# A change to a kernel

A Trainium2 kernel in raw Bass. Each change is traced through the code before it is run; then its result is given, and at the end why.

## The inputs

From the reference program:

~~~python
kernel_name = 'mk_hybrid_d4_jaxref_r8_be2e78'
~~~

The reference program's inputs, by name, type and shape:

~~~text
L0_attn_a_x: float32 [8, 256, 128]
L0_attn_a_in_proj_w: float32 [128, 512]
L0_attn_a_conv_w: float32 [256, 1, 4]
L0_attn_a_conv_b: float32 [256]
L0_attn_a_x_proj_w: float32 [256, 96]
L0_attn_a_dt_proj_w: float32 [64, 256]
L0_attn_a_dt_proj_b: float32 [256]
L0_attn_a_A_log: float32 [256, 16]
L0_attn_a_D: float32 [256]
L0_attn_a_out_proj_w: float32 [256, 128]
L0_attn_b_ln_g: float32 [128]
L0_attn_b_ln_b: float32 [128]
L0_attn_b_Wq: float32 [128, 128]
L0_attn_b_bq: float32 [128]
L0_attn_b_Wk: float32 [128, 128]
L0_attn_b_bk: float32 [128]
L0_attn_b_Wv: float32 [128, 128]
L0_attn_b_bv: float32 [128]
L0_ffn_gate_wi: float32 [128, 512]
L0_ffn_gate_bi: float32 [512]
L0_ffn_gate_wo: float32 [512, 128]
L0_ffn_gate_bo: float32 [128]
L0_ffn_exp_wi: float32 [8, 128, 512]
L0_ffn_exp_bi: float32 [8, 512]
L0_ffn_exp_wo: float32 [8, 512, 128]
L0_ffn_exp_bo: float32 [8, 128]
L1_attn_a_Wq: float32 [1024, 128]
L1_attn_a_bq: float32 [1024]
L1_attn_a_Wk: float32 [1024, 128]
L1_attn_a_bk: float32 [1024]
L1_attn_a_Wv: float32 [1024, 128]
L1_attn_a_bv: float32 [1024]
L1_attn_a_cqw: float32 [1024, 4]
L1_attn_a_cqb: float32 [1024]
L1_attn_a_ckw: float32 [1024, 4]
L1_attn_a_ckb: float32 [1024]
L1_attn_a_cvw: float32 [1024, 4]
L1_attn_a_cvb: float32 [1024]
L1_attn_a_Wo: float32 [128, 1024]
L1_attn_a_bo: float32 [128]
L1_attn_b_q_w: float32 [128, 128]
L1_attn_b_k_w: float32 [128, 128]
L1_attn_b_v_w: float32 [128, 128]
L1_attn_b_b_w: float32 [4, 128]
L1_attn_b_q_cw: float32 [128, 4]
L1_attn_b_k_cw: float32 [128, 4]
L1_attn_b_v_cw: float32 [128, 4]
L1_attn_b_fir_short_w: float32 [4, 32, 5]
L1_attn_b_fir_long_w: float32 [4, 32, 64]
L1_attn_b_mlp1_w: float32 [128, 144]
L1_attn_b_mlp1_b: float32 [128]
L1_attn_b_mlp2_w: float32 [4, 128]
L1_attn_b_mlp2_b: float32 [4]
L1_attn_b_logit_temp: float32 [1]
L1_attn_b_conv_res_logit: float32 [4]
L1_attn_b_norm_w: float32 [32]
L1_attn_b_o_w: float32 [128, 128]
L1_ffn_W_r: float32 [128, 128]
L1_ffn_W_k: float32 [128, 128]
L1_ffn_W_v: float32 [128, 128]
L1_ffn_mu_r: float32 [128]
L1_ffn_mu_k: float32 [128]
L2_attn_a_w_in: float32 [128, 256]
L2_attn_a_b_in: float32 [256]
L2_attn_a_w_gate: float32 [128, 256]
L2_attn_a_b_gate: float32 [256]
L2_attn_a_A: float32 [256, 16, 16]
L2_attn_a_B_ssm: float32 [256, 16]
L2_attn_a_C_ssm: float32 [256, 16]
L2_attn_a_w_out: float32 [256, 128]
L2_attn_a_b_out: float32 [128]
L2_attn_b_weight_qkv: float32 [128, 384]
L2_attn_b_out_w: float32 [128, 128]
L2_attn_b_out_b: float32 [128]
L2_ffn_W: float32 [128, 128]
L2_ffn_b: float32 [128]
L2_ffn_lora_down: float32 [4, 100]
L2_ffn_lora_up: float32 [50, 4]
L2_ffn_down_aux: float32 [100, 128]
L2_ffn_up_aux: float32 [128, 50]
L3_attn_a_W_q: float32 [128, 128]
L3_attn_a_b_q: float32 [128]
L3_attn_a_W_k: float32 [128, 128]
L3_attn_a_b_k: float32 [128]
L3_attn_a_W_v: float32 [128, 128]
L3_attn_a_b_v: float32 [128]
L3_attn_a_W_o: float32 [128, 128]
L3_attn_a_b_o: float32 [128]
L3_attn_b_w_qkv: float32 [384, 128]
L3_attn_b_w_out: float32 [128, 128]
L3_ffn_w1_w: float32 [512, 128]
L3_ffn_w1_s: float32 [512]
L3_ffn_w2_w: float32 [512, 128]
L3_ffn_w2_s: float32 [512]
L3_ffn_h1_w: float32 [512, 512]
L3_ffn_h1_s: float32 [512]
L3_ffn_h2_w: float32 [512, 512]
L3_ffn_h2_s: float32 [512]
L3_ffn_w3_w: float32 [128, 512]
L3_ffn_w3_s: float32 [128]
~~~

## The kernel

This version passes the check below. Parts that the changes do not touch are left out, as marked.

~~~python
from contextlib import ExitStack
import numpy as np
import concourse.bass as bass
from concourse import mybir
F32 = mybir.dt.float32
F16 = mybir.dt.float16
BF16 = mybir.dt.bfloat16
ALU = mybir.AluOpType
ACT = mybir.ActivationFunctionType
X = mybir.AxisListType.X
P = 128
BATCHES = 8
T = 256
SEQS = 2
TOK = SEQS * T
NT = TOK // P
PASSES = BATCHES // SEQS
TPS = T // P
TILES = BATCHES * TPS
BANK = 512
class Named(dict):
    def __getattr__(self, name):
        return self[name]
# ... lines 24 to 35 left out
    def then_inc(self, signal, by=1):
        self.lane.weave.raised(self.lane, signal, self.ins, by, self.at)
        return self
EXP_AND_LN = "natural_log_exp_and_others"
FUNCTION_SETS = {
    ACT.Exp: EXP_AND_LN, ACT.Ln: EXP_AND_LN, ACT.Sqrt: 3, ACT.Silu: 18, ACT.Gelu: 10, ACT.Gelu_apprx_tanh: 11,
# ... lines 42 to 55 left out
class Lane:
# ... lines 57 to 63 left out
    def wait_ge(self, signal, n):
        return signal, n
# ... lines 66 to 81 left out
    def activation(self, out, a, func, **kw):
        cost = 0.19 + columns(out) / 960
        table = FUNCTION_SETS.get(func)
        if table is not None and table != self.engine.table:
            self.engine.table = table
            cost += 1.3
            if table is EXP_AND_LN:
                self.real.preload_act_table_set(EXP_AND_LN)
        return self.sent(self.real.activation(out, a, func, **kw), cost)
    def vector(self, ins, n):
        if self.engine.name == "POOL":
            return self.sent(ins, 0.12 + n / 400, 0.1)
        return self.sent(ins, 0.16 + n / 960)
    def tensor_tensor(self, out, a, b, op):
        return self.vector(self.real.tensor_tensor(out, a, b, op), columns(out))
    def tensor_scalar(self, out, a, p, q, *ops):
        return self.vector(self.real.tensor_scalar(out, a, p, q, *ops), columns(out))
# ... lines 99 to 114 left out
    def memset(self, out, value):
        return self.vector(self.real.memset(out, value), columns(out) // 2)
# ... lines 117 to 121 left out
class Weave:
    def __init__(self, nc):
        self.nc = nc
        self.engines = {name: Engine(name, real) for name, real in (
            ("PE", nc.tensor), ("ACT", nc.scalar), ("DVE", nc.vector), ("POOL", nc.gpsimd), ("SP", nc.sync))}
# ... lines 127 to 163 left out
    def run(self):
        while True:
            best = None
            for e in self.engines.values():
                for lane in e.lanes:
                    if lane.over:
                        continue
                    ready = 0.0 if lane.asked is None else lane.asked[0].when(lane.asked[1])
                    if ready is None:
                        continue
                    key = (max(ready, e.free), lane.rank == BEHIND, ready, lane.rank)
                    if best is None or key < best[0]:
                        best = key, lane
            if best is None:
                break
            self.advance(best[1])
        left = [(l.engine.name, l.rank, l.asked[0].name, l.asked[1], len(l.asked[0].times))
                for e in self.engines.values() for l in e.lanes if not l.over]
        assert not left, left
        return max(e.free for e in self.engines.values())
# ... lines 184 to 194 left out
class Arena:
# ... lines 196 to 206 left out
    def many(self, **shapes):
        return Named({k: self.place(*((s, F32) if not isinstance(s, tuple) else s), name=k)
                      for k, s in shapes.items()})
class Layer:
    def __init__(self, m, names):
# ... lines 212 to 214 left out
        self.s = Named({q.name: q for q in self.signals})
        self.programs = {}
    def run(self, **programs):
        self.programs = programs
        return self
# ... lines 220 to 242 left out
NORM = "stats moments shifted rstd centred turned xT "
def normalize(m, st, L, a, x, tok, moved, bank=0, gamma=None, beta=None, when=None, group=None):
    s = L.s
    b = a.many(stats=[P, NT, 6], moments=[P, NT, 2], shifted=[P, NT], rstd=[P, NT])
    before = st.xs
    def vector(ve):
# ... lines 249 to 252 left out
            if before:
                yield ve.wait_ge(st.x_done, before)
        else:
            yield ve.wait_ge(*when)
        for t in range(NT):
            ve.bn_stats(b.stats[:, t, :], x[:, t, :]).then_inc(s.stats)
        for t in range(NT):
            yield ve.wait_ge(s.stats, t + 1)
            ve.bn_aggr(b.moments[:, t, :], b.stats[:, t, :]).then_inc(s.moments)
        yield ve.wait_ge(s.rstd, 1)
# ... lines 263 to 279 stand in the diff
            act.activation(moved, src, ACT.Copy).then_inc(s.xT)
# ... lines 281 to 287 stand in the diff
    L = Layer(m, NORM + "projected copied gated cleared convolved active low_made low_copied stepped pick thrice bc "
              "absolute decayed logged rectified delta rate dx b_spread c_spread c_copied blank decay drive state part "
              "added skipped output projected_out summed")
    s = L.s
    a = Arena(m, st.first, st.size)
    n_ = normalize(m, st, L, a, x, st.tok[:, :, :], st.xT[:, :])
    b = a.many(gate=[P, ED, TOK], xs=[P, ED, TOK], bc=([96, TOK], BF16), pick=([96, 2 * N], BF16),
               rate=[P, ED * N], delta=[P, ED, TOK], dx=[P, ED, TOK])
    first, then = Arena(m, a.at, a.end - a.at), Arena(m, a.at, a.end - a.at)
    c_ = first.many(conv_in=[P, ED, SEQS, 3 + T], soft=[P, ED, TOK], low=[RANK, TOK], bc_rest=[96, TOK],
                    bc_mid=([96, TOK], BF16), thrice=[P, ED, 3 * 2 * N])
    d = then.many(c_rows=[P, 2, TOK], decay=[P, ED, 2, TOK], state=[P, 2, ED, TOK],
                  part=[P, 3, TOK])
# ... lines 301 to 352 left out
    def scalar(act):
# ... lines 354 to 367 left out
        for c in range(ED):
            yield act.wait_ge(s.stepped, c + 1)
            act.activation(c_.soft[:, c, :], st.ps(2 + c), ACT.Abs,
                           bias=w.dt_bias[:, c:c + 1]).then_inc(s.absolute)
        for c in range(ED):
            yield act.wait_ge(s.absolute, c + 1)
            act.activation(c_.soft[:, c, :], c_.soft[:, c, :], ACT.Exp, scale=-1.0).then_inc(s.decayed)
        act.activation(b.rate[:, :], w.A_log, ACT.Exp).then_inc(s.decayed)
        for c in range(ED):
            yield act.wait_ge(s.decayed, c + 1)
            act.activation(c_.soft[:, c, :], c_.soft[:, c, :], ACT.Ln, bias=1.0).then_inc(s.logged)
# ... lines 379 to 382 left out
        for n in range(N):
            for c in range(ED):
                if n >= 2:
                    yield act.wait_ge(s.state, ED * (n - 2) + c + 1)
                act.activation(inner(d.decay[:, c, n % 2, :]), inner(b.delta[:, c, :]), ACT.Exp,
                               scale=b.rate[:, N * c + n:N * c + n + 1]).then_inc(s.decay)
# ... lines 389 to 392 left out
    def vector(ve):
# ... lines 394 to 434 left out
                if n >= 2:
                    yield ve.wait_ge(s.part, ED * (n - 2) + c + 1)
                ve.tensor_tensor_scan(d.state[:, n % 2, c, :], d.decay[:, c, n % 2, :],
                                      drive[:, c, :], 0.0, ALU.mult, ALU.add).then_inc(s.state)
        for c in range(ED):
            yield ve.wait_ge(s.added, ED * (N - 1) + c + 1)
            ve.scalar_tensor_tensor(y[:, c, :], b.xs[:, c, :], w.D[:, c:c + 1], st.ps(2 + c),
                                    ALU.mult, ALU.add).then_inc(s.skipped)
            yield ve.wait_ge(s.skipped, c + 1)
            ve.tensor_tensor(y[:, c, :], y[:, c, :], b.gate[:, c, :], ALU.mult).then_inc(s.output)
# ... lines 445 to 451 stand in the diff
        yield po.wait_ge(m.load["l0a"], 16)
        for c in range(ED):
            po.tensor_copy(c_.thrice[:, c, :].rearrange("p (r n) -> p r n", r=3),
                           w.x_proj[:, c * 96 + RANK:c * 96 + 96].unsqueeze(1)
                           .to_broadcast([P, 3, 2 * N])).then_inc(s.thrice)
        yield po.wait_ge(s.dx, ED)
        po.memset(d.decay[:, :, :, 0:TOK:T], 0.0).then_inc(s.blank)
        for n in range(N):
            yield po.wait_ge(s.c_copied, n + 1)
            for c in range(ED):
                k = ED * n + c
                yield po.wait_ge(s.state, k + 1)
                if k >= 3:
                    yield po.wait_ge(s.added, k - 2)
                po.tensor_tensor(d.part[:, k % 3, :], d.state[:, n % 2, c, :], d.c_rows[:, n % 2, :],
                                 ALU.mult).then_inc(s.part)
    st.xs += 1
    return L.run(PE=tensor, ACT=scalar, DVE=vector, POOL=pool)
SELU_ALPHA = 1.6732632423543772848170429916717
SELU_SCALE = 1.0507009873554804934193349852946
def experts(m, st, x):
# ... lines 473 to 477 left out
    L = Layer(m, NORM + "up grown fell hidden down logits top both share weight scaled combined turned_w "
              "turned_copied bias summed")
    s = L.s
    a = Arena(m, st.first, st.size)
    n_ = normalize(m, st, L, a, x, st.tok[:, :, :], st.xT[:, :])
    b = a.many(grown=[P, RING, TOK], hidden=[P, FC, TOK], logits=[P, NT, P], top=[P, NT, 8], both=[P, NT],
               weight=[P, NT, E], scaled=[P, NT, E], turned=[E, TOK])
    def tensor(pe):
# ... lines 486 to 516 left out
        mm.then_inc(s.bias)
    def scalar(act):
        yield from n_.scalar(act)
        yield act.wait_ge(m.selu_ready, 3)
        for k in range(UNITS):
# ... lines 522 to 524 left out
            act.activation(b.grown[:, k % RING, :], st.ps(k % 2), ACT.Exp,
                           bias=m.bias_grown[:, k:k + 1]).then_inc(s.grown)
        yield act.wait_ge(s.turned_w, 1)
        act.activation(b.turned[:, :], st.ps(0)[0:E, :], ACT.Copy).then_inc(s.turned_copied)
    def vector(ve):
# ... lines 530 to 573 left out
            yield from selu(k)
            if k + 1 < UNITS:
                yield from fall(k + 1)
            e, f = divmod(k, FC)
            if f == 1 and e == 1:
                yield from gate()
            if f == 1 and e >= 2:
                yield from combine(e - 1)
        yield from combine(NETS - 1)
        yield ve.wait_ge(s.combined, NT * E)
# ... lines 584 to 590 stand in the diff
    G = NT * H
    L = Layer(m, NORM + "inner_stats inner_moments inner_shifted inner_rstd inner_centred inner_turned inner_xT "
              "q k v k_bias k_inverse q_bias peak q_low q_exp total q_share kpeak k_exp k_share turned_k turned_q kt qt "
              "v_done mixed mix_done out summed")
    s = L.s
    a = Arena(m, st.first, st.size)
    outer = normalize(m, st, L, a, x, st.tok[:, :, :], st.xT[:, :])
    inner_ = Named(s=Named({k: s["inner_" + k] for k in NORM.split()}))
    b = a.many(inner=[P, NT, P], q=[P, NT, P], peak=[P, G], total=[P, G], k=[P, TOK], kpeak=[P, SEQS],
               ksum=[P, SEQS], kt=[P, NT, P], v=[P, NT, P], qT=[P, TOK], mix=[P, SEQS, P])
    tok, xT = st.tok, st.xT
    n_ = normalize(m, st, inner_, a, tok[:, :, :], b.inner[:, :, :], xT[:, :], bank=1, gamma=w.ln_g, beta=w.ln_b,
                   when=(s.centred, NT), group="l0b")
    heads = lambda q: q.rearrange("p t (h d) -> p (t h) d", d=D)
    spread = lambda q: q.unsqueeze(2).to_broadcast([P, G, D])
    def tensor(pe):
# ... lines 607 to 624 left out
        yield pe.wait_ge(s.kt, 1)
        yield pe.wait_ge(s.v_done, 1)
        for q in range(SEQS):
            for h in range(TPS):
                mm = pe.matmul(st.tiles(1)[:, q, :], b.kt[:, q * TPS + h, :], b.v[:, q * TPS + h, :],
                               start=(h == 0), stop=(h == TPS - 1))
        mm.then_inc(s.mixed)
        yield pe.wait_ge(s.mix_done, 1)
        yield pe.wait_ge(s.qt, 1)
        for t in range(NT):
# ... lines 635 to 640 stand in the diff
            r = slice(q * T, (q + 1) * T)
            act.activation(b.k[:, r], st.ps(1)[:, r], ACT.Exp, bias=b.kpeak[:, q:q + 1],
                           accum_out=b.ksum[:, q:q + 1]).then_inc(s.k_exp)
        yield act.wait_ge(s.q_low, 1)
        act.activation(b.q[:, :, :], b.q[:, :, :], ACT.Exp).then_inc(s.q_exp)
        yield act.wait_ge(s.turned_k, 1)
        act.activation(b.kt[:, :, :], st.tiles(3), ACT.Copy).then_inc(s.kt)
        yield act.wait_ge(s.turned_q, 1)
        act.activation(b.qT[:, :], st.ps(0), ACT.Copy).then_inc(s.qt)
    def vector(ve):
        yield from outer.vector(ve)
# ... lines 652 to 676 left out
        ve.tensor_reduce(b.total[:, :], heads(b.q[:, :, :]), X, ALU.add).then_inc(s.total)
        yield ve.wait_ge(s.total, 1)
        ve.reciprocal(b.total[:, :], b.total[:, :]).then_inc(s.total)
        yield ve.wait_ge(s.total, 2)
        ve.tensor_tensor(heads(b.q[:, :, :]), heads(b.q[:, :, :]), spread(b.total[:, :]), ALU.mult
                         ).then_inc(s.q_share)
        yield ve.wait_ge(s.mixed, 1)
        ve.tensor_tensor(b.mix[:, :, :], st.tiles(1)[:, 0:SEQS, :],
                         m.heads8.unsqueeze(1).to_broadcast([P, SEQS, P]), ALU.mult).then_inc(s.mix_done)
        ve.tensor_tensor(x, x, tok[:, :, :], ALU.add).then_inc(s.summed)
# ... lines 687 to 697 stand in the diff
    WINDOW = 64
    NEAR = P + WINDOW
    KEYS = NEAR + P
    TURN = 64
    RING = 2
    L = Layer(m, NORM + "cleared projected copied begun convolved squared fill_q fill_k fill_v root_log root "
              "k_log k_root v_copied cosed sined rotated scaled scores exps mixed inverse normed out kept "
              "back biased summed")
    s = L.s
    a = Arena(m, st.first, st.size)
    n_ = normalize(m, st, L, a, x, st.tok[:, :, :], st.xT[:, :])
    b = a.many(conv_in=[P, 2, SEQS, 3 + T], conv=[P, 4, TOK], turned=[P, 2, TOK], qk=[P, 2, 2, TOK],
               square=[P, 2, TOK], k_inv=[P, 2, NT, 2], v=[P, 2, NT, P], probs=[P, RING, 2, KEYS],
               inverse=[P, 2, T], oT=[P, 2, TOK])
# ... lines 712 to 814 left out
    def scalar(act):
# ... lines 816 to 818 left out
        def copy(k):
# ... lines 820 to 825 left out
            act.activation(b.conv_in[:, k % 2, :, 3:], seqs(st.ps(1)), ACT.Identity,
                           bias=w.l1_bqkv[:, j:j + 1]).then_inc(s.copied)
# ... lines 828 to 835 left out
            act.activation(seqs(b.conv[:, place(k), :]), b.conv_in[:, k % 2, :, 0:T], ACT.Identity,
                           bias=w.l1_tap_bias[:, j:j + 1], scale=w.l1_taps[:, 4 * j:4 * j + 1]).then_inc(s.begun)
# ... lines 838 to 843 left out
        def roots(g):
            yield act.wait_ge(s.fill_q, g + 1)
            act.activation(b.square[:, 0, :], st.ps(1), ACT.Ln, scale=float(D), bias=m.tiny_q[:, 0:1]
                           ).then_inc(s.root_log)
            yield act.wait_ge(s.root_log, g + 1)
            act.activation(b.square[:, 0, :], b.square[:, 0, :], ACT.Exp, scale=-0.5).then_inc(s.root)
# ... lines 850 to 853 left out
            act.activation(k_inv, st.ps(1)[:, 0:2 * NT], ACT.Ln, bias=w.tiny[:, 0:1]).then_inc(s.k_log)
            yield act.wait_ge(s.k_log, g + 1)
            act.activation(k_inv, k_inv, ACT.Exp, scale=-0.5).then_inc(s.k_root)
# ... lines 857 to 861 left out
        def exps(u):
# ... lines 863 to 866 left out
            for j in range(2):
                yield act.wait_ge(s.scores, 2 * u + j + 1)
                for i, (at, n) in enumerate(((0, NEAR), (NEAR, P))):
                    act.activation(b.probs[:, u % RING, j, at:at + n], st.ps(2 + j)[:, at:at + n], ACT.Exp,
                                   scale=b.k_inv[:, g % 2, TPS * q + i, j:j + 1]).then_inc(s.exps)
# ... lines 872 to 892 left out
    def vector(ve):
# ... lines 894 to 919 left out
        def scale(g):
            yield ve.wait_ge(s.root, g + 1)
# ... lines 922 to 939 left out
        yield from scale(0)
        for g in range(CT):
# ... lines 942 to 944 left out
            yield from norm(2 * g)
            if more:
                yield from convolve(3 * g + 4)
                yield from rotate(g + 1, 0)
                yield from convolve(3 * g + 5)
                yield from rotate(g + 1, 1)
            yield from norm(2 * g + 1)
            if more:
                yield from scale(g + 1)
        yield ve.wait_ge(s.biased, 1)
# ... lines 955 to 961 stand in the diff
                yield po.wait_ge(s.convolved, 3 * (3 * g + r + 1))
                if g >= 2:
                    yield po.wait_ge(s.scores, 2 * SEQS * (g - 1))
                po.tensor_tensor(seqs(b.qk[:, g % 2, r, :]), seqs(b.conv[:, place(3 * g + r), :]), both(w.cosine),
                                 ALU.mult).then_inc(s.cosed)
    def sync(sp):
        H = TURN // 2
        for g in range(CT):
            for r in range(2):
                k = 3 * g + r
                yield sp.wait_ge(s.convolved, 3 * (k + 1))
                if g >= 1:
                    yield sp.wait_ge(s.rotated, 2 * (g - 1) + r + 1)
                src, dst = b.conv[:, place(k), :], b.turned[:, r, :]
                for at in range(0, P, H):
                    to = at + H if at % TURN == 0 else at - H
                    sp.dma_start(dst[to:to + H, :], src[at:at + H, :]).then_inc(turns[r], 16)
    st.xs += 1
    return L.run(PE=tensor, ACT=scalar, DVE=vector, POOL=pool, SP=sync)
def channel_mix(m, st, x):
    w = m.w
    L = Layer(m, NORM + "cleared rest part mixed r k relued squared gated v y summed")
    s = L.s
    a = Arena(m, st.first, st.size)
    b = a.many(shifted=[P, SEQS, 1 + T], xr=[P, TOK], xk=[P, TOK], rest=[P, 2], gate=[P, NT, P],
               k=[P, TOK], y=[P, NT, P])
    n_ = normalize(m, st, L, a, x, st.tok[:, :, :], b.shifted[:, :, 1:])
    def vector(ve):
        yield from n_.vector(ve)
        yield ve.wait_ge(m.load["l1f"], 16)
        ve.memset(b.shifted[:, :, 0:1], 0.0).then_inc(s.cleared)
# ... lines 993 to 996 left out
        for j, out in enumerate((b.xk, b.xr)):
            ve.tensor_scalar(seqs(out[:, :]), b.shifted[:, :, 0:T], b.rest[:, j:j + 1], None, ALU.mult).then_inc(s.part)
        for j, out in enumerate((b.xk, b.xr)):
            yield ve.wait_ge(s.part, j + 1)
            o = seqs(out[:, :])
            ve.scalar_tensor_tensor(o, b.shifted[:, :, 1:], w.mu[:, j:j + 1], o, ALU.mult, ALU.add).then_inc(s.mixed)
# ... lines 1003 to 1016 left out
        yield pe.wait_ge(s.squared, 1)
        for t in range(NT):
            mm = pe.matmul(st.tiles(2)[:, t, :], tile(b.k, t), w.l1_wv, start=True, stop=True)
        mm.then_inc(s.v)
    def scalar(act):
        yield from n_.scalar(act)
        yield act.wait_ge(s.k, 1)
        act.activation(b.k[:, :], st.ps(0), ACT.Relu).then_inc(s.relued)
        yield act.wait_ge(s.relued, 1)
        act.activation(b.k[:, :], b.k[:, :], ACT.Square).then_inc(s.squared)
# ... lines 1027 to 1033 stand in the diff
    LONG, SHORT = 64, 5
    PAD = LONG - 1
    PER = P // CH
    BY_PE, BY_VECTOR = 16, 30
    RING = 3
    LEVELS = 5
    S = 4
    G = NT * H
    L = Layer(m, NORM + "projected copied cleared convolved active v_active beta_made beta_open beta shorts longs scaled "
              "filtered turned_qk turned_v taken taken_v squared sums shifted_n root normed kb turned_again taken_again "
# ... lines 1044 to 1050 left out
    n_ = normalize(m, st, L, a, x, st.tok[:, :, :], st.xT[:, :])
# ... lines 1052 to 1054 left out
    b = a.many(v_in=[P, SEQS, PAD + T], long=[P, TOK], k=[P, NT, P], qn=[P, TOK], kn=[P, TOK], kbn=[P, TOK],
               kb=[P, NT, P], beta=[P, G])
    first, then, last = (Arena(m, a.at, a.end - a.at) for _ in range(3))
    c = first.many(conv_in=[P, 3, SEQS, 3 + T], conv=[P, 3, TOK], square=[P, 2, NT, P], q=[P, NT, P],
                   scaled=[P, RING, P], norm=[P, 2 * G], shifted=[P, 2 * G], root=[P, 2 * G])
# ... lines 1060 to 1064 left out
    f = last.many(mixT=[P, NT, H, P], w_tok=[P, NT, P], wT=[P, TOK], adj=[P, NT, P], state=[P, SEQS, P],
# ... lines 1066 to 1193 left out
    def scalar(act):
# ... lines 1195 to 1216 left out
        for i in range(BY_PE):
            if i >= RING:
                yield act.wait_ge(s.filtered, i - RING + 1)
            act.activation(c.scaled[:, i % RING, :], m.ident, ACT.Copy, scale=w.d_long[:, i:i + 1]
# ... lines 1221 to 1242 left out
    def products(act):
        yield act.wait_ge(s.longs, BY_VECTOR - BY_PE + 1)
        yield act.wait_ge(s.turned_f, 1)
        for k in range(LONG - BY_VECTOR):
            if k >= RING:
                yield act.wait_ge(s.long, k - RING + 1)
            act.activation(e.product[:, k % RING, :, :], b.v_in[:, :, BY_VECTOR + k:BY_VECTOR + k + T], ACT.Copy,
                           scale=w.d_long[:, BY_VECTOR + k:BY_VECTOR + k + 1]).then_inc(s.product)
    def vector(ve):
# ... lines 1252 to 1280 left out
        yield ve.wait_ge(s.root, 1)
        for r in range(2):
            qk = grouped((c.q, b.k)[r][:, :, :])
            ve.tensor_tensor(qk, qk, c.root[:, G * r:G * r + G].unsqueeze(2).to_broadcast([P, G, D]), ALU.mult
# ... lines 1285 to 1339 left out
                yield ve.wait_ge(s.qs, SEQS * i + q + 1)
                ve.tensor_tensor(grouped1(f.adj[r, t, :]), e.y[r, t, :, 0:D],
                                 grouped1(st.ps(2 + q)[r, 256:256 + P]), ALU.subtract).then_inc(s.adj)
            if i == CHUNKS - 1:
                continue
            for q in range(SEQS):
                yield ve.wait_ge(s.gain, SEQS * i + q + 1)
                ve.tensor_tensor(f.state[:, q, :], st.ps(q)[:, 0:P], w.heads32, ALU.mult).then_inc(s.state)
        yield ve.wait_ge(s.mixed, 1)
        yield ve.wait_ge(s.qs_kept, SEQS)
# ... lines 1350 to 1356 stand in the diff
        po.tensor_tensor(c.root[:, :], c.shifted[:, :], m.minus_half[:, 0:2 * G], ALU.pow).then_inc(s.root)
        long = seqs(b.long[:, :])
        for k in range(LONG - BY_VECTOR):
            yield po.wait_ge(s.product, k + 1)
            if k:
                yield po.wait_ge(s.long, k)
            po.tensor_tensor(long, long, e.product[:, k % RING, :, :], ALU.add).then_inc(s.long)
        yield from gate.pool(po)
    gate = gate_sources(m, st, x, L, o, Arena(m, mark, a.end - mark), H, D)
    st.xs += 1
    return L.run(PE=tensor, ACT=scalar, ACT_2=products, DVE=vector, POOL=pool)
def gate_sources(m, st, x, L, o, a, H, D):
# ... lines 1369 to 1372 left out
    b = a.many(mean=[P, S, G], centred=[P, S, G, D], square=[P, S, G, D], stat=[P, NT, H, S * S],
               statT=[H * S * S, TOK], logit=[P, G, S], peak=[P, G], total=[P, G], mixed=[P, G, D], sq=[P, G],
               rms=[P, G], oT=[P, TOK])
# ... lines 1376 to 1380 left out
    def vector(ve):
# ... lines 1382 to 1387 left out
        ve.tensor_reduce(stat(2), src, X, ALU.add, apply_absolute_value=True).then_inc(s.size)
# ... lines 1389 to 1407 left out
        ve.tensor_scalar(b.logit[:, :, :], b.logit[:, :, :], m.cool[:, 0:1], None, ALU.mult).then_inc(s.logit)
# ... lines 1409 to 1424 left out
        yield step(ve.tensor_tensor(residual, residual, m.keep[:, :].unsqueeze(1).to_broadcast([P, NT, H]), ALU.add))
# ... lines 1426 to 1446 left out
    def pool(po):
        yield po.wait_ge(s.orms, 2)
        po.tensor_tensor(b.rms[:, :], b.sq[:, :], m.minus_half[:, 0:G], ALU.pow).then_inc(s.oroot)
    def scalar(act):
# ... lines 1451 to 1458 left out
        for h in range(H):
            yield act.wait_ge(s.up, h + 1)
            act.activation(hidden[:, h, :], st.ps((h + 1) % 4), ACT.Gelu_apprx_tanh, bias=w.mlp1_b
                           ).then_inc(s.hidden)
        yield act.wait_ge(s.low, 2)
        act.activation(b.logit[:, :, :], b.logit[:, :, :], ACT.Exp).then_inc(s.exps)
# ... lines 1465 to 1501 left out
    return Named(tensor=tensor, scalar=scalar, vector=vector, pool=pool)
# ... lines 1503 to 1505 left out
CH = 2 * P
def ready(m):
    w = m.w
    L = Layer(m, "")
    def vector(ve):
# ... lines 1511 to 1513 left out
        ve.tensor_scalar(m.bias_grown[:, :], w.ffn_bi, float(np.log(SELU_ALPHA)), None, ALU.add
                         ).then_inc(m.selu_ready)
        yield ve.wait_ge(m.temp_log, 3)
        ve.scalar_tensor_tensor(m.cool[:, :], w.logit_temp, 0.0, m.cool[:, :], ALU.max, ALU.add).then_inc(m.cool_ready)
        yield ve.wait_ge(m.cool_ready, 1)
        ve.reciprocal(m.cool[:, :], m.cool[:, :]).then_inc(m.cool_ready)
    def scalar(act):
        yield act.wait_ge(m.load["rows"], 16)
        act.activation(m.cool[:, :], w.logit_temp, ACT.Abs).then_inc(m.temp_log)
        yield act.wait_ge(m.temp_log, 1)
        act.activation(m.cool[:, :], m.cool[:, :], ACT.Exp, scale=-1.0).then_inc(m.temp_log)
        yield act.wait_ge(m.temp_log, 2)
        act.activation(m.cool[:, :], m.cool[:, :], ACT.Ln, bias=1.0).then_inc(m.temp_log)
        act.activation(m.keep[:, :], w.conv_res, ACT.Sigmoid).then_inc(m.keep_ready)
    return L.run(DVE=vector, ACT=scalar)
def prepare(m, a):
    w = m.w
    CT, N, S = 2, 16, 16
    L = Layer(m, "step ahead stored zeros")
# ... lines 1533 to 1559 left out
    def pool(po):
        step = Steps(s.ahead)
        yield po.wait_ge(m.load["l2p"], 16)
        yield step(po.tensor_copy(b.ahead[:, :, 0, :], w.s_B.rearrange("p (c n) -> p c n", c=CT)))
        for i in range(1, S):
            yield step(po.tensor_tensor(b.terms[:, :, :, :], A,
                                        b.ahead[:, :, i - 1, :].unsqueeze(2).to_broadcast([P, CT, N, N]), ALU.mult))
            for half in (8, 4, 2, 1):
                out = b.terms[:, :, :, 0:half] if half > 1 else b.ahead[:, :, i, :].unsqueeze(3)
                yield step(po.tensor_tensor(out, b.terms[:, :, :, 0:half], b.terms[:, :, :, half:2 * half], ALU.add))
    def sync(sp):
        lags = m.lags.rearrange("(c p) k -> p c k", p=P)
        yield sp.wait_ge(s.zeros, 1)
        for c in range(CT):
            sp.dma_start(lags[:, c, 0:P - 1], b.product[:, 0, :, :].rearrange("p a b -> p (a b)")[:, 0:P - 1]
                         ).then_inc(m.filter_stored, 16)
        yield sp.wait_ge(s.step, 8 * 2 + 1 + 2 * (S - 1) + 4)
        sp.dma_start(lags[:, :, P - 1:P - 1 + T], b.filter[:, :, :]).then_inc(m.filter_stored, 16)
    return L.run(DVE=vector, POOL=pool, SP=sync)
# ... lines 1579 to 1581 left out
def project_channels(m, st, x, k):
    w = m.w
    L = Layer(m, NORM + "flipped kept_back u gate u_kept logit gated")
    s = L.s
    a = Arena(m, st.first, st.size)
    n_ = normalize(m, st, L, a, x, st.tok[:, :, :], st.xT[:, :])
    b = a.many(back=[P, TOK], logit=[P, SEQS, TPS, CH])
# ... lines 1589 to 1591 left out
    bias = lambda r: w.s_row[:, CH * r:CH * r + CH].unsqueeze(1).to_broadcast([P, TPS, CH])
# ... lines 1593 to 1615 left out
        for q in range(SEQS):
            yield act.wait_ge(s.logit, q + 1)
            act.activation(cells(o.y, q), b.logit[:, q, :, :], ACT.Sigmoid).then_inc(m.gates)
    def vector(ve):
        yield from n_.vector(ve)
        yield ve.wait_ge(m.load["rows"], 16)
        for q in range(SEQS):
            yield ve.wait_ge(s.gate, q + 1)
            ve.tensor_tensor(b.logit[:, q, :, :], half(2 + q), bias(1), ALU.add).then_inc(s.logit)
        yield ve.wait_ge(*m.channels_free)
# ... lines 1626 to 1632 stand in the diff
    s = L.s
    o = m.channels
    a = Arena(m, m.ring_after, m.ring_after_size)
    yT = a.place([P, 2, TOK], name="yT")
    WIDE = 24
    COLS = 8
    BANKS = -(-CH // WIDE)
    GROUPS = CH // WINDOWS
    before = st.xs
    bank = lambda k: m.ps[:, k % 8, :]
    def columns_of(k, t):
        return t % TPS * BATCHES + (NT * k + t) // TPS
    def sync(sp):
        yield sp.wait_ge(m.filter_stored, 48)
        yield sp.wait_ge(*m.ring_free[0])
        yield sp.wait_ge(*m.ring_free[1])
        for g in range(GROUPS):
            if g >= SLOTS:
                yield sp.wait_ge(s.used, g - SLOTS + 1)
            sp.dma_start(m.ring[:, g % SLOTS, :, :], windows(m, WINDOWS * g, WINDOWS)).then_inc(m.slots[g % SLOTS], 16)
    def tensor(pe):
        yield pe.wait_ge(m.us, BATCHES)
        for g in range(GROUPS):
# ... lines 1656 to 1658 left out
            for k in range(WINDOWS):
                c = WINDOWS * g + k
                n = TILES * min(COLS, CH - c)
                out = bank(c // WIDE)[:, TILES * (c % WIDE):TILES * (c % WIDE) + n]
                h = m.ring[:, g % SLOTS, k, :]
                u = o.u[:, c:c + n // TILES, :].rearrange("p c n -> p (c n)")
# ... lines 1665 to 1693 left out
    def vector(ve):
        yield ve.wait_ge(m.load["rows"], 16)
        yield ve.wait_ge(m.us, BATCHES)
        ve.tensor_tensor(every[:, :, :], every[:, :, :], m.rows("s_bout", TILES), ALU.add).then_inc(s.biased)
        yield ve.wait_ge(m.gates, BATCHES)
        for k in range(BANKS):
# ... lines 1700 to 1702 left out
            made = bank(k)[:, 0:TILES * (end - WIDE * k)].rearrange("p (c n) -> p c n", n=TILES)
# ... lines 1704 to 1709 left out
    return L.run(SP=sync, PE=tensor, ACT=scalar, DVE=vector)
def widen(m):
    w = m.w
    RANK, DD, UD = 4, 100, 50
    L = Layer(m, "low low_kept")
# ... lines 1715 to 1735 left out
    return L.run(PE=tensor, ACT=scalar, DVE=vector)
def low_rank_linear(m, st, x):
    L = Layer(m, NORM + "out biased summed")
    s = L.s
    a = Arena(m, st.first, st.size)
    n_ = normalize(m, st, L, a, x, st.tok[:, :, :], st.xT[:, :])
    def tensor(pe):
        yield from n_.tensor(pe)
        yield pe.wait_ge(m.wide_ready, 2)
        yield pe.wait_ge(s.xT, 1)
        for t in range(NT):
            mm = pe.matmul(st.tiles(1)[:, t, :], tile(st.xT, t), m.wide[:, :], start=True, stop=True)
        mm.then_inc(s.out)
    def vector(ve):
        yield from n_.vector(ve)
        yield ve.wait_ge(s.centred, NT)
        ve.tensor_tensor(x, x, m.rows("f_b", NT), ALU.add).then_inc(s.biased)
        yield ve.wait_ge(s.biased, 1)
# ... lines 1754 to 1760 stand in the diff
    HI = P - LOW
    L = Layer(m, NORM + "x16 made low part whole q_scaled scores peak exps inverse share turned_p turned_kept "
              "y y_kept out biased summed")
    s = L.s
    a = Arena(m, st.first, st.size)
    n_ = normalize(m, st, L, a, x, st.tok[:, :, :], st.xT[:, :])
    b = a.many(x16=([P, TOK], F16), low=([P, 2, 3, TOK], F16), qk=[P, 2, TOK], v=[P, NT, P],
               probs=[P, NT, T], peak=[P, NT], total=[P, NT], pT=[P, SEQS, TPS, T], yT=[P, TOK])
    xT = st.xT
    def tensor(pe):
# ... lines 1771 to 1817 left out
    def scalar(act):
# ... lines 1819 to 1823 left out
        for t in range(NT):
            yield act.wait_ge(s.peak, 2 * (t // 2) + 2)
            act.activation(b.probs[:, t, :], st.ps(3 if t < 2 else 0)[:, (t % 2) * T:(t % 2 + 1) * T], ACT.Exp,
                           bias=b.peak[:, t:t + 1], accum_out=b.total[:, t:t + 1]).then_inc(s.exps)
# ... lines 1828 to 1834 left out
    def vector(ve):
# ... lines 1836 to 1851 left out
            if t % 2 == 0:
                yield ve.wait_ge(s.scores, t + 2)
            ve.tensor_reduce(b.peak[:, t:t + 1], st.ps(3 if t < 2 else 0)[:, (t % 2) * T:(t % 2 + 1) * T], X, ALU.max,
                             negate=True).then_inc(s.peak)
        for t in range(NT):
            yield ve.wait_ge(s.exps, t + 1)
            ve.reciprocal(b.total[:, t:t + 1], b.total[:, t:t + 1]).then_inc(s.inverse)
            yield ve.wait_ge(s.inverse, t + 1)
            ve.tensor_scalar(b.probs[:, t, :], b.probs[:, t, :], b.total[:, t:t + 1], None, ALU.mult).then_inc(s.share)
        yield ve.wait_ge(s.biased, 1)
# ... lines 1862 to 1868 stand in the diff
    return small_heads(m, st, x, m.w.e_qkv, m.w.e_out, None, None, False, "l3b")
def small_heads(m, st, x, w_qkv, w_out, bias, out_bias, rotary, group):
    H, D, W = 16, 8, 32
    HG = P // W
    GROUPS = H // HG
    UNITS = GROUPS * SEQS
    KEYS = P + T
    L = Layer(m, NORM + "projected kept blank placed rotated v turned_k k_kept turned_q q_kept scores peak top turned_t "
              "t_kept scores_t exps mixed mixed_kept oturned inverse normed yturned okept out biased")
    s = L.s
    a = Arena(m, st.first, st.late_size)
    n_ = normalize(m, st, L, a, x, st.tok[:, :, :], st.xT[:, :])
    b = a.many(wide_q=[P, NT, H, W], wide_v=[P, NT, H, W], kT=[P, GROUPS, TOK], qT=[P, GROUPS, TOK],
# ... lines 1882 to 1884 left out
    e = then.many(probs=[P, 2, HG, KEYS], outT=[P, GROUPS, TOK])
# ... lines 1886 to 1978 left out
    def scalar(act):
# ... lines 1980 to 1991 left out
            yield act.wait_ge(s.turned_t, g + 1)
            act.activation(b.qT[:, g, :], st.ps(g), ACT.Copy).then_inc(s.t_kept)
        for u in range(UNITS):
            if u >= 2:
                yield act.wait_ge(s.mixed, u - 1)
            for k in range(2):
                yield act.wait_ge(s.scores_t, 2 * u + k + 1)
                act.activation(e.probs[:, u % 2, 2 * k:2 * k + 2, :], st.tiled(2 * k, 2)[:, :, 0:KEYS], ACT.Exp,
                               scale=float(D) ** -0.5).then_inc(s.exps)
# ... lines 2001 to 2007 stand in the diff
        po.memset(c.wide_k[:, :, :, D + 1:], 0.0).then_inc(s.blank)
        po.memset(b.wide_v[:, :, :, D:D + 1], 1.0).then_inc(s.blank)
        po.memset(b.wide_v[:, :, :, D + 1:], 0.0).then_inc(s.blank)
        if bias is None:
            yield po.wait_ge(s.kept, NT)
        else:
            yield po.wait_ge(s.rotated, 1)
        po.tensor_copy(b.wide_v[:, :, :, 0:D], c.qkv[:, :, 2 * P:3 * P].rearrange("p t (h d) -> p t h d", d=D)
                       ).then_inc(s.v)
    def vector(ve):
# ... lines 2018 to 2021 left out
        if bias is not None:
            ve.tensor_tensor(c.qkv[:, :, :], c.qkv[:, :, :], bias.unsqueeze(1).to_broadcast([P, NT, 3 * P]),
# ... lines 2024 to 2078 left out
    return L.run(PE=tensor, ACT=scalar, DVE=vector, POOL=pool)
def deep_network(m, st, x):
    w = m.w
    C = 4
    L = Layer(m, NORM + "one two silu first h1 second h2 third out y")
    s = L.s
    a = Arena(m, st.first, st.late_size)
    n_ = normalize(m, st, L, a, x, st.tok[:, :, :], st.xT[:, :])
    b = a.many(silu=[P, C, TOK], a=[P, C, TOK], b=[P, C, TOK], c=[P, C, TOK], y=[P, NT, P])
# ... lines 2088 to 2116 left out
    def scalar(act):
        yield from n_.scalar(act)
        for c in range(C):
            yield act.wait_ge(s.one, c + 1)
            act.activation(b.silu[:, c, :], st.ps(2 * (c % 2)), ACT.Silu, scale=w.g_scales[:, c:c + 1]
                           ).then_inc(s.silu)
        for k, (src, made, done) in enumerate(((b.b, s.h1, s.second), (b.c, s.h2, s.third))):
            for c in range(C):
                yield act.wait_ge(made, c + 1)
                act.activation(src[:, c, :], st.ps(c), ACT.Gelu,
                               scale=w.g_scales[:, C * (2 + k) + c:C * (2 + k) + c + 1]).then_inc(done)
    def vector(ve):
        yield from n_.vector(ve)
        yield ve.wait_ge(m.load["rows"], 16)
        for c in range(C):
            yield ve.wait_ge(s.two, c + 1)
            yield ve.wait_ge(s.silu, c + 1)
            ve.scalar_tensor_tensor(b.a[:, c, :], st.ps(2 * (c % 2) + 1), w.g_scales[:, C + c:C + c + 1],
                                    b.silu[:, c, :], ALU.mult, ALU.mult).then_inc(s.first)
        yield ve.wait_ge(s.out, 1)
        ve.tensor_tensor(b.y[:, :, :], st.tiles(0), m.rows("g_s3", NT), ALU.mult).then_inc(s.y)
# ... lines 2138 to 2144 stand in the diff
LOW_END = 16512
HIGH_END = 229344
RING_SIZE = SLOTS * WINDOWS * T * 4
class Machine:
    def __init__(self, nc, a, out, spans):
        self.nc, self.a, self.out, self.spans = nc, a, out, spans
        self.weave = Weave(nc)
        self.named = 0
        self.load = {}
        self.found = {}
# ... lines 2155 to 2174 left out
        build(m)
def build(m):
    low = Arena(m, LOW_END, HIGH_END - LOW_END)
    held = {}
    for group in ("const", "rows", "l0a", "l0b", "l1f", "l1b"):
        held[group] = m.hold(low, group)
    block = low.at
    held["ffn"] = m.hold(low, "ffn")
    late = Arena(m, block, low.at - block)
    for group in LATE:
# ... lines 2185 to 2191 stand in the diff
    first_r = first_a + size
    first_b = first_r + RING_SIZE
    region = Arena(m, first_r, RING_SIZE)
    held["l1a"], held["masks"] = m.hold(region, "l1a"), m.hold(region, "masks")
    region = Arena(m, first_r, RING_SIZE)
    held["l2p"] = m.hold(region, "l2p")
    m.ring = Arena(m, first_r, RING_SIZE).place([P, SLOTS, WINDOWS, T], name="ring")
    m.w = Named(m.found)
# ... lines 2200 to 2205 stand in the diff
    x_in, x_out, m.filter_stored = Signal("x_in"), Signal("x_out"), Signal("filter_stored")
    m.made_16, m.selu_ready, m.cool_ready = Signal("made_16"), Signal("selu_ready"), Signal("cool_ready")
    m.temp_log, m.keep_ready, m.wide_ready = Signal("temp_log"), Signal("keep_ready"), Signal("wide_ready")
    m.us, m.gates = Signal("us"), Signal("gates")
    m.slots = [Signal(f"slot_{k}") for k in range(SLOTS)]
    A = Stream(m, "a", 0, first_a, size)
    B = Stream(m, "b", 4, first_b, size)
    for st, pair in ((A, keep.stream_a), (B, keep.stream_b)):
        st.two, st.xT = pair, pair[:, 1, :]
        st.tok = pair[:, 0, :].rearrange("p (t n) -> p t n", t=NT)
# ... lines 2216 to 2219 left out
    x = lambda k: keep.x[:, NT * k:NT * k + NT, :]
# ... lines 2221 to 2225 left out
    ch = Arena(m, first_a + size - 2 * CH * TILES * 4, 2 * CH * TILES * 4)
    m.channels = ch.many(u=[P, CH, TILES], y=[P, CH, TILES])
# ... lines 2228 to 2233 left out
    layers["a"].append(state_space(m, A, keep.x))
# ... lines 2235 to 2243 left out
        st.late_size = st.size
        for k in pairs:
            layers[st.name] += [layer(m, st, x(k)) for layer in PHASE_TWO]
            done[k] = (st.x_done, st.xs)
    def first_loads(sp):
        order = ("const", "masks", "l0a", "rows", "ffn", "l0b", "l1a", "l1f", "l1b")
        for group in order:
            src = m.a[group]
            if group == "rows":
                src = src.to_broadcast([P, src.shape[1]])
# ... lines 2254 to 2260 stand in the diff
        sp.dma_start(held["l2p"][:, :], m.a["l2p"]).then_inc(m.load["l2p"], 16)
        yield sp.wait_ge(m.filter_stored, 48)
        sp.dma_start(held["l1a"][:, :], m.a["l1a"]).then_inc(m.load["l1a"], 16)
    def late_loads(sp):
        for free in ffn_free:
            yield sp.wait_ge(*free)
        for group in LATE:
            sp.dma_start(held[group][:, :], m.a[group]).then_inc(m.load[group], 16)
    def stores(sp):
        for k in (0, 1, 2, 3):
            yield sp.wait_ge(*done[k])
            sp.dma_start(m.out_of(k), x(k)).then_inc(x_out, 16)
        yield sp.wait_ge(x_out, 16 * PASSES)
# ... lines 2274 to 2285 stand in the diff
        m.weave.add({name: chain(layers[st.name], name) for name in ("PE", "ACT", "ACT_2", "DVE", "POOL", "SP")},
                    rank + 1)
    m.weave.add({name: chain([ready(m)], name) for name in ("ACT", "DVE")}, 0)
    m.weave.add({name: chain([filters], name) for name in ("DVE", "POOL", "SP")}, BEHIND)
    m.weave.add({"SP": filter_loads}, BEHIND)
    m.weave.add({"SP": late_loads}, BEHIND)
    m.weave.add({"SP": stores}, BEHIND)
    m.weave.run()
def chunks(a):
    import numpy as _np
# ... lines 2296 to 2426 left out
~~~

## The check

Each version is built for the chip and then run in the instruction-level simulator with its race detector on. The run must end, and the outputs must be finite and agree with the reference within bounds. A version can fail by a data race, a semaphore race, a deadlock, NaN or inf, wrong values, a read of memory that it has not written, or a refusal by the build. The simulator fills memory that was never written with NaN and refuses most reads of bytes that still belong to an earlier tile. The race detector takes semaphore waits and drains, with what follows from them, as order. Queue order serves between TensorE's matmuls and transposes, except in the row-tile case below; on another engine it does not order a compute instruction's write after an earlier compute instruction's read, whatever the distance. It also counts as data races, when nothing orders them, two engines on one PSUM bank and 32-partition quadrant, reads included; two matmuls from different row tiles of one tiling mode into one bank and quadrant; and two Pool instructions in which different Q7 cores both read or both write the same 16 partitions, the cores being counted from each operand's start partition. A wait on an engine's compute instruction covers its earlier compute instructions. Most reads of SBUF or PSUM bytes last written under another tensor's name are refused, padding included.

## Change 1, to the kernel above

~~~diff
--- before.py
+++ after.py
@@ -263,17 +263,18 @@
         for t in range(NT):
             ve.tensor_scalar(tok[:, t, :], x[:, t, :], b.moments[:, t, 0:1], b.rstd[:, t:t + 1],
                              ALU.subtract, ALU.mult).then_inc(s.centred)
-    def pool(po):
-        yield po.wait_ge(m.made_16, 5)
-        yield po.wait_ge(s.moments, NT)
-        po.tensor_scalar(b.shifted[:, :], b.moments[:, :, 1], 1e-5, None, ALU.add).then_inc(s.shifted)
-        yield po.wait_ge(s.shifted, 1)
-        po.tensor_tensor(b.rstd[:, :], b.shifted[:, :], m.minus_half[:, 0:NT], ALU.pow).then_inc(s.rstd)
     def tensor(pe):
         for t in range(NT):
             yield pe.wait_ge(s.centred, t + 1)
             pe.transpose(st.tiles(bank)[:, t, :], tok[:, t, :], m.ident).then_inc(s.turned)
+    def root(act):
+        yield act.wait_ge(m.made_16, 6)
+        yield act.wait_ge(s.moments, NT)
+        act.activation(b.shifted[:, :], b.moments[:, :, 1], ACT.Ln, bias=m.little[:, 0:1]).then_inc(s.shifted)
+        yield act.wait_ge(s.shifted, 1)
+        act.activation(b.rstd[:, :], b.shifted[:, :], ACT.Exp, scale=-0.5).then_inc(s.rstd)
     def scalar(act):
+        yield from root(act)
         yield act.wait_ge(s.turned, NT)
         src = st.ps(bank) if len(moved.shape) == 2 else seqs(st.ps(bank))
         if gamma is None:
@@ -281,7 +282,7 @@
         else:
             yield act.wait_ge(m.load[group], 16)
             act.activation(moved, src, ACT.Identity, bias=beta, scale=gamma).then_inc(s.xT)
-    return Named(vector=vector, pool=pool, tensor=tensor, scalar=scalar)
+    return Named(vector=vector, tensor=tensor, root=root, scalar=scalar)
 def mamba(m, st, x):
     w = m.w
     ED, N, RANK = 2, 16, 64
@@ -445,7 +446,6 @@
         yield ve.wait_ge(s.projected_out, 1)
         ve.tensor_tensor(x, x, st.tiles(0), ALU.add).then_inc(st.x_done)
     def pool(po):
-        yield from n_.pool(po)
         po.tensor_tensor(b.pick[:, :], m.ident16[0:96, 0:32], m.ident16[0:96, 32:64], ALU.add).then_inc(s.pick)
         yield po.wait_ge(s.pick, 1)
         po.tensor_tensor(b.pick[:, :], b.pick[:, :], m.ident16[0:96, 64:96], ALU.add).then_inc(s.pick)
@@ -584,7 +584,7 @@
         yield ve.wait_ge(s.bias, 1)
         ve.tensor_tensor(x, x, st.tiles(1), ALU.add).then_inc(st.x_done)
     st.xs += 1
-    return L.run(PE=tensor, ACT=scalar, DVE=vector, POOL=n_.pool)
+    return L.run(PE=tensor, ACT=scalar, DVE=vector)
 def linear_attention(m, st, x):
     w = m.w
     H, D = 16, 8
@@ -635,6 +635,7 @@
             mm = pe.matmul(st.tiles(2)[:, t, :], tile(b.qT, t), b.mix[:, t // TPS, :], start=True, stop=True)
         mm.then_inc(s.out)
     def scalar(act):
+        yield from outer.root(act)
         yield from n_.scalar(act)
         yield act.wait_ge(s.kpeak, 1)
         for q in range(SEQS):
@@ -687,11 +688,8 @@
         yield ve.wait_ge(s.summed, 1)
         yield ve.wait_ge(s.out, 1)
         ve.tensor_tensor(x, x, st.tiles(2), ALU.add).then_inc(st.x_done)
-    def pool(po):
-        yield from outer.pool(po)
-        yield from n_.pool(po)
     st.xs += 1
-    return L.run(PE=tensor, ACT=scalar, DVE=vector, POOL=pool)
+    return L.run(PE=tensor, ACT=scalar, DVE=vector)
 def windowed_attention(m, st, x):
     w = m.w
     CT, D = 8, 64
@@ -955,7 +953,6 @@
         yield ve.wait_ge(s.back, 1)
         ve.tensor_tensor(x, x, st.tiles(1), ALU.add).then_inc(st.x_done)
     def pool(po):
-        yield from n_.pool(po)
         yield po.wait_ge(m.load["const"], 16)
         for g in range(CT):
             for r in range(2):
@@ -1027,7 +1024,7 @@
         yield act.wait_ge(s.r, 1)
         act.activation(b.gate[:, :, :], st.tiles(1), ACT.Sigmoid).then_inc(s.gated)
     st.xs += 1
-    return L.run(PE=tensor, ACT=scalar, DVE=vector, POOL=n_.pool)
+    return L.run(PE=tensor, ACT=scalar, DVE=vector)
 def delta_rule(m, st, x):
     w = m.w
     H, D, CH = 4, 32, 32
@@ -1350,7 +1347,6 @@
         ve.tensor_tensor(o.src[:, 2, :, :], f.qs[:, :, :], st.tiles(0), ALU.add).then_inc(s.out)
         yield from gate.vector(ve)
     def pool(po):
-        yield from n_.pool(po)
         yield po.wait_ge(s.sums, 2)
         po.tensor_scalar(c.shifted[:, :], c.norm[:, :], 1e-6, None, ALU.add).then_inc(s.shifted_n)
         yield po.wait_ge(s.shifted_n, 1)
@@ -1626,7 +1622,7 @@
         for q in range(SEQS):
             yield ve.wait_ge(s.u, q + 1)
             ve.tensor_tensor(cells(o.u, q), half(q), bias(0), ALU.add).then_inc(m.us)
-    return L.run(PE=tensor, ACT=scalar, DVE=vector, POOL=n_.pool)
+    return L.run(PE=tensor, ACT=scalar, DVE=vector)
 def state_space(m, st, every):
     w = m.w
     L = Layer(m, "used gated turned kept out biased")
@@ -1754,7 +1750,7 @@
         yield ve.wait_ge(s.out, 1)
         ve.tensor_tensor(x, x, st.tiles(1), ALU.add).then_inc(st.x_done)
     st.xs += 1
-    return L.run(PE=tensor, ACT=n_.scalar, DVE=vector, POOL=n_.pool)
+    return L.run(PE=tensor, ACT=n_.scalar, DVE=vector)
 def mixed_attention(m, st, x):
     w = m.w
     LOW = 32
@@ -1862,7 +1858,7 @@
         yield ve.wait_ge(s.out, 1)
         ve.tensor_tensor(x, x, st.tiles(0), ALU.add).then_inc(st.x_done)
     st.xs += 1
-    return L.run(PE=tensor, ACT=scalar, DVE=vector, POOL=n_.pool)
+    return L.run(PE=tensor, ACT=scalar, DVE=vector)
 def causal_attention_a(m, st, x):
     return small_heads(m, st, x, m.w.c_qkv, m.w.c_out, m.w.c_bqkv, "c_bout", True, "l3a")
 def causal_attention_b(m, st, x):
@@ -2001,7 +1997,6 @@
         yield act.wait_ge(s.yturned, 1)
         act.activation(e.outT[:, 0, :], st.ps(0), ACT.Copy).then_inc(s.okept)
     def pool(po):
-        yield from n_.pool(po)
         yield po.wait_ge(s.rstd, 1)
         po.memset(b.wide_q[:, :, :, D:], 0.0).then_inc(s.blank)
         po.memset(c.wide_k[:, :, :, D:D + 1], 1.0).then_inc(s.blank)
@@ -2138,7 +2133,7 @@
         yield ve.wait_ge(s.y, 1)
         ve.tensor_tensor(x, x, b.y[:, :, :], ALU.add).then_inc(st.x_done)
     st.xs += 1
-    return L.run(PE=tensor, ACT=scalar, DVE=vector, POOL=n_.pool)
+    return L.run(PE=tensor, ACT=scalar, DVE=vector)
 PHASE_ONE = (mamba, experts, linear_attention, experts, windowed_attention, channel_mix, delta_rule, channel_mix)
 PHASE_TWO = (low_rank_linear, mixed_attention, low_rank_linear, causal_attention_a, deep_network,
              causal_attention_b, deep_network)
@@ -2185,7 +2180,7 @@
         held[group] = m.hold(late, group)
     keep = low.many(minus_half=[P, 64], ident16=([P, P], BF16), after=([P, P], BF16), far=([P, 320], BF16), ones=[P, 64],
                     low=[P, 2, P], wide=[P, P], w16=([P, 3 * P], F16), bias_kept=[P, 36], bias_fallen=[P, 36],
-                    bias_grown=[P, 36], cool=[P, 1], keep=[P, 4], x=[P, TILES, P], stream_a=[P, 2, TOK], stream_b=[P, 2, TOK])
+                    bias_grown=[P, 36], cool=[P, 1], little=[P, 1], keep=[P, 4], x=[P, TILES, P], stream_a=[P, 2, TOK], stream_b=[P, 2, TOK])
     room = HIGH_END - low.at
     size = (room - RING_SIZE) // 2 // 32 * 32
     first_a = low.at
@@ -2200,6 +2195,7 @@
     m.ident, m.heads8, m.tiny_q = m.w.ident, m.w.heads8, m.w.tiny_q
     m.minus_half, m.ident16, m.after, m.far, m.ones = keep.minus_half, keep.ident16, keep.after, keep.far, keep.ones
     m.low, m.wide, m.w16, m.cool, m.keep = keep.low, keep.wide, keep.w16, keep.cool, keep.keep
+    m.little = keep.little
     m.bias_kept, m.bias_fallen, m.bias_grown = keep.bias_kept, keep.bias_fallen, keep.bias_grown
     for group in EARLY + ("l1a",) + LATE:
         m.load[group] = Signal(f"load_{group}")
@@ -2254,7 +2250,7 @@
             sp.dma_start(held[group][:, :], src).then_inc(m.load[group], 16)
             if group == "const":
                 sp.dma_start(keep.x[:, :, :], m.a["x"].rearrange("b (h p) d -> p (b h) d", p=P)).then_inc(x_in, 16)
-        yield sp.wait_ge(m.made_16, 5)
+        yield sp.wait_ge(m.made_16, 6)
     def filter_loads(sp):
         for st in streams:
             yield sp.wait_ge(st.x_done, 5)
@@ -2274,12 +2270,13 @@
     def constants(po):
         po.memset(m.minus_half[:, :], -0.5).then_inc(m.made_16)
         po.memset(m.ones[:, :], 1.0).then_inc(m.made_16)
+        po.memset(m.little[:, :], 1e-5).then_inc(m.made_16)
         yield po.wait_ge(m.load["const"], 16)
         yield po.wait_ge(m.load["masks"], 16)
         po.tensor_copy(m.ident16[:, :], m.ident).then_inc(m.made_16)
         po.tensor_copy(m.after[:, :], m.w.after).then_inc(m.made_16)
         po.tensor_copy(m.far[:, :], m.w.far).then_inc(m.made_16)
-        yield po.wait_ge(m.made_16, 5)
+        yield po.wait_ge(m.made_16, 6)
     m.out_of = lambda k: m.out[SEQS * k:SEQS * k + SEQS].rearrange("b (h p) d -> p (b h) d", p=P)
     m.weave.add({"POOL": constants, "SP": first_loads}, 0)
     for rank, st in enumerate(streams):
~~~

### Trace

1. The hunks, in order.
 - `normalize`: `pool` goes (waits on `made_16` 5, `moments`; `shifted`, `rstd` by add and pow). `root(act)` arrives with Ln and Exp on ScalarE, run at the head of `scalar`; the returned names change.
 - `mamba`: `yield from n_.pool(po)` leaves `pool`, ahead of `b.pick`.
 - `experts`, `channel_mix`, `project_channels`, `low_rank_linear`, `mixed_attention`, `deep_network`: no POOL program.
 - `linear_attention`: `outer.root` goes before `n_.scalar`; POOL dropped.
 - `windowed_attention`, `delta_rule`, `small_heads`: `n_.pool` leaves the head of `pool`.
 - `build`: new `little=[P, 1]`, `m.little`, one more memset raising `made_16`; its waits go 5 to 6.

2. The arithmetic of `root`. Ln takes `moments[:, :, 1]` plus `little` = 1e-5, then Exp with scale -0.5, giving (var + 1e-5)^-0.5. The Trainium skill's ScalarE page gives `out = func(scale * in + bias)` with a per-partition `[128,1]` bias, and an exp error of at most some hundreds of ULP. A variance is not negative, so Ln sees at least 1e-5. The operands are SBUF fp32. The values hold.

3. Is `little` written before its first read? `po.memset(m.little[:, :], 1e-5)` raises `made_16`. The six increments are minus_half, ones, little, ident16, after, far, and `act.wait_ge(m.made_16, 6)` needs all six. No partial count can pass, so the read is ordered.

4. Do the chains inside `normalize` close? `act.wait_ge(s.moments, NT)` is NT = 4, raised by four `bn_aggr`. `shifted` is raised once and waited as 1; `rstd` is raised once and DVE waits `s.rstd, 1`. Then DVE raises `centred` four times, PE raises `turned` four times, and `scalar` waits `turned` at NT after `root`. ScalarE does not need `turned` before producing `rstd`, so no cycle arises there. In `linear_attention`, `outer.root` runs first, then the inner root waits on the inner `moments`, which hang from the outer `centred`. That order runs forward too.

5. Pool programs that lost their head, the easy ones. `delta_rule` begins `po.wait_ge(s.sums, 2)`. `small_heads` begins `po.wait_ge(s.rstd, 1)`, which is now raised by ScalarE after `moments`, so it still follows the previous layer's `x_done` through DVE. `windowed_attention` waits on `load["const"]` and then `s.convolved` before its first `cosed` write. Each still has a wait on its own layer's data ahead of the first access.

6. The Pool program of `mamba`. Its first line is now
 `po.tensor_tensor(b.pick[:, :], m.ident16[0:96, 0:32], m.ident16[0:96, 32:64], ALU.add)`
 with no wait in front. The removed generator held `yield po.wait_ge(m.made_16, 5)` and `po.wait_ge(s.moments, NT)`. Question: what else puts the write of `ident16` ahead of this read? The writer is `po.tensor_copy(m.ident16[:, :], m.ident)` in `constants`, behind `po.wait_ge(m.load["const"], 16)` and `po.wait_ge(m.load["masks"], 16)`.

7. `constants` and `mamba.pool` are separate lanes of one engine: `m.weave.add({"POOL": constants, "SP": first_loads}, 0)` against the stream programs at `rank + 1`. The closing `yield po.wait_ge(m.made_16, 6)` in `constants` keeps only that lane from being picked. `run` picks the lane with the least `(max(ready, e.free), lane.rank == BEHIND, ready, lane.rank)`.
 - Start: both lanes have `asked` None, ready 0.0; rank 0 wins and emits three memsets. The cost is 0.12 + n / 400 each, with n half the columns: about 0.2, 0.2 and 0.12.
 - Then `constants` asks for `load["const"]` at 16. Its ready time is either None (skipped) or the finish of a DMA; the skill's DMA page gives about 2 µs fixed for one.
 - The mamba lane has key (about 0.5, False, 0.0, 1). It is the smaller, so the pick add is emitted before the copy that makes `ident16`.
 So the Pool queue holds the reader of `ident16` ahead of its writer. The code of `chain` and of the lane's advance is left out; the printed `n_.pool` line and the explicit `x_done` wait in `normalize` show that layers carry such waits themselves.

8. The consequence on the first pass: `m.ident16[0:96, 0:64]` is read with nobody having written it under that name. `keep` is made by `low.many`, and the only printed writer of `ident16` is that `tensor_copy`. The memory is unwritten at that moment. Even with the queue the other way round, the skill's GPSIMD page says consecutive Pool instructions are not a barrier between Q7 cores, though here each core would stay on its own partitions.

9. The same missing wait on the second pair of a stream. `b.pick` lies after 160 B of norm buffers, 4096 of gate, 4096 of xs and 1024 of bc, so at about 9376 to 9440 of the arena. In `channel_mix`, `b.k` lies after shifted 2056, xr 2048, xk 2048, rest 8 and gate 2048, so from about 8208 to 10256, padding aside. With no POOL program in `channel_mix`, the Pool lane goes from `delta_rule` toward the next `mamba` and writes `pick` unordered with ScalarE's writes of `k`. The `thrice` copies wait only on `load["l0a"]`, long satisfied. This is a race, but later in the run.

10. Space: `little` adds 4 bytes per partition before padding; no sum is needed.

11. Weighing. Met first is the pick add in the first `mamba`, reading `ident16` before it exists, certain under the printed scheduling rule. The later overlap with `b.k` and the unordered pair read/copy of `ident16` are data races, ranked behind. NaN reaching outputs would be a later face of the same read. The forecast is a read of memory never written.

Verdict before the run: it reads memory that it has not written, or goes out of bounds (chance of passing: 4 in 100).

### Result

The version read memory that it had not written, or went out of bounds.

~~~text
RuntimeError: Attempt to read data for sbuf tensor ident16_15_63 (id: 20) accessed memory that's uninitialized
~~~

## Trying a fix

Steps 6 to 8 found it: `ident16_15_63` (id 20) is the `m.ident16` that mamba's first pick add reads. The repair must order that add after the copy into `ident16` and, for step 9, after the previous layer; `s.rstd` at 1 carries both through ScalarE.

~~~diff
--- before.py
+++ after.py
@@ -447,4 +447,5 @@
         ve.tensor_tensor(x, x, st.tiles(0), ALU.add).then_inc(st.x_done)
     def pool(po):
+        yield po.wait_ge(s.rstd, 1)
         po.tensor_tensor(b.pick[:, :], m.ident16[0:96, 0:32], m.ident16[0:96, 32:64], ALU.add).then_inc(s.pick)
         yield po.wait_ge(s.pick, 1)
~~~

ScalarE raises `rstd` once, after its waits on six `made_16` increments and four `moments`, so the pick add follows the copy into `ident16` and the previous `x_done`. No cycle arises, since `root` needs nothing from mamba's Pool program, and `run` skips that lane until `rstd` has been raised, so its wait is queued behind the copies in `constants`. The other Pool programs start behind waits on their own layer. What remains is a fault hidden behind this early stop, in left-out lines, or the accuracy of Ln and Exp against the bounds. Chance of passing: 85 in 100.

The patched version passed the check.

The run confirms that the `rstd` wait cures the unwritten read; the patched version was not run on a chip. Step 9's overlap had not been reached before, so the pass shows only that the check finds no race with this wait in place. The wait adds slightly more order than needed: `pick` reads nothing of `root`, yet it now also waits for the Ln and Exp behind `moments`.

## Why change 1 failed

A version can fail by a read of memory that it has not written: the check says so. What protected the `pick` add before the change was the pair `yield po.wait_ge(m.made_16, 5)` and `yield po.wait_ge(s.moments, NT)` in `n_.pool`, run at its head in the same lane. A chip would be harmed: with the reader queued ahead of the writer, `pick` would be built from stale bytes.

The trace in hindsight. The forecast was right. Steps 6 to 8 decided it and hold: the missing wait, the separate lanes and the picking rule.

Recounted: three memsets cost about 0.2, 0.2 and 0.12; `pick` lies at 160 + 4096 + 4096 + 1024 = 9376 to 9440; `b.k` of `channel_mix` at 8208 to 10256, padding aside.

Step 7 rested partly on the left-out `chain` and lane advance; the result bears that reading out. Step 9's overlap rests on the left-out order in which the layers are chained; the failing run stopped earlier, so that race was never seen. In the patched version the `rstd` wait stands ahead of that write, and `rstd` follows `moments`, which follows the previous layer's `x_done`.

To carry over. When a removed helper carried waits as well as work, list what each wait guarded in the caller's later lines, and check any constant made in another lane, of the same engine or of another, and any space that an earlier layer used.
